# A change to a kernel

A Trainium2 kernel in raw Bass. Each change is traced through the code before it is run; then its result is given, and at the end why.

## The inputs

From the reference program:

~~~python
kernel_name = 'mk_hybrid_d1_jaxref_r8_8c681b'
~~~

The reference program's inputs, by name, type and shape:

~~~text
L0_attn_a_x: float32 [16, 256, 128]
L0_attn_a_gamma: float32 [1, 1, 128]
L0_attn_a_beta: float32 [1, 1, 128]
L0_attn_a_w_qkv: float32 [128, 384]
L0_attn_a_w_out: float32 [128, 128]
L0_attn_a_b_out: float32 [128]
L0_attn_b_w_qkv: float32 [384, 128]
L0_attn_b_b_qkv: float32 [384]
L0_attn_b_w_o: float32 [128, 128]
L0_attn_b_b_o: float32 [128]
L0_attn_b_w_iq: float32 [256, 128]
L0_attn_b_b_iq: float32 [256]
L0_attn_b_w_ik: float32 [64, 128]
L0_attn_b_b_ik: float32 [64]
L0_attn_b_w_iw: float32 [4, 128]
L0_attn_b_b_iw: float32 [4]
L0_ffn_Wr: float32 [128, 8]
L0_ffn_br: float32 [8]
L0_ffn_W1: float32 [8, 128, 512]
L0_ffn_b1: float32 [8, 512]
L0_ffn_W2: float32 [8, 512, 128]
L0_ffn_b2: float32 [8, 128]
~~~

## The kernel

This version passes the check below. Parts that the changes do not touch are left out, as marked.

~~~python
from contextlib import ExitStack
import numpy as np
import concourse.bass as bass
from concourse import mybir
F32 = mybir.dt.float32
BF16 = mybir.dt.bfloat16
I32 = mybir.dt.int32
U32 = mybir.dt.uint32
ALU = mybir.AluOpType
ACT = mybir.ActivationFunctionType
AX = mybir.AxisListType
P = 128
B, S, D = 16, 256, 128
C = S // P
T = B * C
TOKENS = B * S
HEADS, DIM_HEAD = 4, 32
IDX_HEADS, IDX_DIM, TOP_K = 4, 64, 32
E, F = 8, 512
FC = F // P
NT = T + E - 1
GROUP_STEPS = {0: 1, 2: 2, 4: 3}
TURN, HEAD = 6, 8
TE_LEN = 48
EARLY = 24
EPS = 1e-5
ROW = 2 * D + 1
NEG = -3.0e38
KEEP_ROUTE, KEEP_GATHER = 32, 60
MAGIC = 1.5 * 2.0**30
W1_AT, B1_AT, B2_AT, W2_AT = 0, F, F + FC, F + FC + D
W1_LEN, W_LEN = W2_AT, W2_AT + F
CONSTS = [("ident", P), ("blocks", P), ("ones", P), ("below", P), ("cos", S), ("sin", S), ("jth", TE_LEN),
          ("down", E), ("keep", E * T), ("step", E), ("part", 1)]
FIRST = 3 * P
CONST_AT, CONST_LEN = {}, 0
# ... lines 37 to 43 left out
    cos, sin = np.cos(ang).T, np.sin(ang).T
# ... lines 45 to 60 left out
    def __init__(self, base, unroll=1, turn=0):
        self.base, self.unroll, self.turn = base, unroll, turn
    def item(self, lag):
        return self.base - lag + self.unroll * self.turn
    def slot(self, lag, ring):
        return (self.base - lag) % ring
    def lap(self, lag, ring):
        return (self.base - lag) // ring + self.unroll // ring * self.turn
    def on(self, lag, items):
        return not isinstance(self.turn, int) or 0 <= self.base - lag < items
def steps(eng, items, lag, head, unroll, ahead=0):
    turns = (items - ahead - head) // unroll
    for s in range(head):
        yield Step(s)
    with eng.Fori(0, turns) as turn:
        for k in range(unroll):
            yield Step(head + k, unroll, turn)
    for s in range(head + turns * unroll, items + lag):
        yield Step(s)
def after(eng, sem, count):
    if not isinstance(count, int) or count > 0:
        eng.wait_ge(sem, count)
def alone(eng, sem, count, passed):
    if not isinstance(count, int) or count > 0:
        eng.wait_ge(sem, count)
        eng.sem_inc(passed, 1)
def build(nc, x, w_attn, w_idx, w_experts, b1_cols, b2, w_router, cols, b_out, b_o, b_iw, b_r, consts, out):
    with ExitStack() as ctx:
        def sb(name, shape, dt=F32):
            return ctx.enter_context(nc.sbuf_tensor(name, shape, dt))
        def sem(name):
            return ctx.enter_context(nc.semaphore(name))
        def sems(name, n):
            return [sem(f"{name}{i}") for i in range(n)]
        bank = [ctx.enter_context(nc.psum_tensor(f"bank{i}", [P, 512], F32)) for i in range(8)]
        rows_dram = [nc.dram_tensor(f"rows{i}", [TOKENS, ROW], F32, kind="Internal").ap() for i in range(2)]
        x2_dram = nc.dram_tensor("x2", [TOKENS, D], F32, kind="Internal").ap()
        X = sb("X", [P, T, D])
        cst = sb("cst", [P, CONST_LEN])
        WE = sb("WE", [P, E, W_LEN])
        WA = sb("WA", [P, 4 * D])
        WR = sb("WR", [P, E])
        COL = sb("COL", [P, 10])
        WB = sb("WB", [P, 10 * D])
        WVO = sb("WVO", [P, D])
        bout_bc = sb("bout_bc", [P, D])
        bo_bc = sb("bo_bc", [P, D])
        bv_bc = sb("bv_bc", [P, D])
        bv_rep = sb("bv_rep", [P, P])
        rowc = sb("rowc", [1, C * IDX_HEADS])
# ... lines 111 to 116 left out
        xf = [sb(f"xf{i}", [P, C, D]) for i in range(2)]
        xfT = [sb(f"xfT{i}", [P, S]) for i in range(2)]
# ... lines 119 to 122 left out
        logits = sb("logits", [P, T, E])
        def const(name):
            a, b = CONST_AT[name]
            return cst[:, a:b]
        ident, ones = const("ident"), const("ones")
# ... lines 128 to 174 left out
        G_RING = 6
# ... lines 176 to 189 left out
        qk = [big[:, i * 4 * S:(i + 1) * 4 * S].rearrange("p (k s) -> p k s", k=4) for i in range(2)]
        qr = [sb(f"qr{i}", [P, 2, S]) for i in range(2)]
        iq = [sb(f"iq{i}", [P, 2, S]) for i in range(2)]
        ik = [sb(f"ik{i}", [P, S]) for i in range(2)]
# ... lines 194 to 201 left out
        lg = [sb(f"lg{i}", [P, C, S]) for i in range(2)]
# ... lines 203 to 205 left out
        pinv = sb("pinv", [P, C])
# ... lines 207 to 213 left out
        a_ctx, a_cm, a_einv, a_G, a_Gs = sem("a_ctx"), sem("a_cm"), sem("a_einv"), sem("a_G"), sem("a_Gs")
        a_H, a_Hs, a_out, a_xres, a_pt = sem("a_H"), sem("a_Hs"), sem("a_out"), sem("a_xres"), sem("a_pt")
        c_half = sem("c_half")
        tails = []
        for n in "ab":
            tails.append({k: sem(f"{n}t_{k}") for k in
                          ("x", "st", "mv", "ve", "rs", "xf", "T", "xfT", "R", "lg")} | {
                          "store": sems(f"{n}t_store", 2), "rest": sem(f"{n}t_rest")})
        rt = {k: sem(f"r_{k}") for k in ("v", "sub", "exp", "exp0", "gate", "rank", "tot", "tab", "tiles", "part", "col", "slots",
                                        "inv", "idx", "te", "mask")}
        ffns = [{k: sem(f"f{n}_{k}") for k in
                 ("T", "xgT", "w1", "H", "hA", "hV", "Y", "gm", "yb", "y")} | {
                 "g": sems(f"f{n}_g", G_RING), "s": sems(f"f{n}_s", G_RING)} for n in range(2)]
        b_ = {k: sem(f"b_{k}") for k in
              ("wvo", "row", "vo", "iwe", "st", "mv", "ve", "rs", "nb", "xb", "T", "xbT", "pj", "pje", "rp", "qr",
               "idx", "rel", "prt", "hs", "s1", "wk", "v", "pen", "S", "ttr", "exp", "PT", "prT", "PV",
               "pinv", "xo")} | {"x": sems("b_x", 2)}
        def xrows(dram, b, lo, hi):
            return dram[bass.ds(b * S, S), lo:hi].rearrange("(c p) d -> p c d", p=P)
        def tiles(b):
            return bass.ds(b * C, C)
        def loaded(engine, table, at, count, top):
            _, values = nc.values_load_multi_w_load_instructions(
                table[0:1, bass.ds(at, count)], engines=(engine,), min_val=0, max_val=top,
                skip_runtime_bounds_check_because="they were clamped when they were written")
            return values
        def incidences(eng, lag):
            yield from (Step(s) for s in range(HEAD))
            with eng.Fori(0, (T - HEAD) // TURN) as turn:
                for k in range(TURN):
                    yield Step(HEAD + k, TURN, turn)
            yield from (Step(s) for s in range(T, NT + lag))
        def opens(st, lag):
            return (st.base - HEAD) % TURN == 0 or st.base == lag or st.base == T
        block = ctx.enter_context(nc.Block())
        @block.sync
        def _(sp):
            per = T // 4
            for g in range(4):
                sp.dma_start(X[:, g * per:(g + 1) * per, :],
                             x[g * per * P:(g + 1) * per * P, :].rearrange("(c p) d -> p c d", p=P)).then_inc(ld_x[g], 16)
                if g == 0:
                    sp.dma_start(cst[:, 0:FIRST], consts[:, 0:FIRST]).then_inc(ld_c, 16)
                    sp.dma_start(COL[:, :], cols).then_inc(ld_c, 16)
                    sp.dma_start(WA[:, :], w_attn).then_inc(ld_c, 16)
            sp.dma_start(bout_bc[:, :], b_out.partition_broadcast(P)).then_inc(ld_w, 16)
            sp.dma_start(cst[:, FIRST:], consts[:, FIRST:]).then_inc(ld_wb, 16)
            sp.dma_start(WR[:, :], w_router).then_inc(ld_w, 16)
            for c in range(C):
                sp.dma_start(rowc[:, c * IDX_HEADS:(c + 1) * IDX_HEADS], b_iw).then_inc(ld_w, 16)
            sp.dma_start(br_bc[:, :], b_r.rearrange("a e -> (a e)").partition_broadcast(P)).then_inc(ld_w, 16)
            sp.dma_start(WB[:, :], w_idx).then_inc(ld_wb, 16)
            sp.dma_start(bo_bc[:, :], b_o.partition_broadcast(P)).then_inc(ld_wb, 16)
            sp.dma_start(WE[:, :, W1_AT:B1_AT], w_experts[:, :, 0:F]).then_inc(ld_we, 16)
            sp.dma_start(WE[:, :, B1_AT:B2_AT], b1_cols).then_inc(ld_we, 16)
            sp.dma_start(WE[:, :, B2_AT:W2_AT], b2.partition_broadcast(P)).then_inc(ld_we, 16)
            sp.dma_start(WE[:, :, W2_AT:W_LEN], w_experts[:, :, F:2 * F]).then_inc(ld_we, 16)
            def store_rows(n, st, lag, x_of):
                t, dram = tails[n], rows_dram[n]
                b, r = st.item(lag), st.slot(lag, 2)
                sp.wait_ge(t["xf"], b + 1)
                sp.dma_start(xrows(dram, b, 0, D), xf[r][:, :, :]).then_inc(t["store"][r], 16)
                sp.wait_ge(t["x"], b + 1)
                sp.dma_start(xrows(dram, b, D, 2 * D), x_of(b, r)).then_inc(t["store"][r], 16)
            def store_gates(n):
                for k, (lo, hi) in enumerate(((0, EARLY), (EARLY, T))):
                    sp.wait_ge(rt["gate"], 2 * n + k + 1)
                    sp.dma_start(rows_dram[n][lo * P:hi * P, 2 * D:ROW].rearrange("(c p) d -> p c d", p=P),
                                 gate[:, lo:hi].unsqueeze(2), allow_slow_non_contiguous=True).then_inc(tails[n]["rest"], 16)
            for st in steps(sp, B, 0, 4, 2):
                store_rows(0, st, 0, lambda b, r: X[:, tiles(b), :])
            store_gates(0)
            for st in steps(sp, T, 0, HEAD, TURN):
                j, r = st.item(0), st.slot(0, G_RING)
                sp.wait_ge(ffns[0]["y"], j + E)
                sp.dma_start(x2_dram[bass.ds(j * P, P), :], xg[:, bass.ds(j, 1), D:2 * D].rearrange("p a d -> p (a d)")
                             ).then_inc(ffns[0]["s"][r], 16)
            for st in steps(sp, B, 0, 4, 2):
                store_rows(1, st, 0, lambda b, r: X[:, tiles(b), :])
            store_gates(1)
            for i in range(G_RING):
                sp.wait_ge(ffns[1]["s"][i], 16 * len(range(i, T, G_RING)))
        @block.gpsimd
        def _(pool):
            pool.memset(eps[:, :], EPS)
# ... lines 299 to 302 left out
            per = T // 4
            def deviations(g, lo=0, hi=per):
                cs = slice(g * per + lo, g * per + hi)
                pool.wait_ge(a_var, g + 1)
                pool.tensor_tensor(r1[:, :, cs], v1[:, :, cs], mhalf[:, :, lo:hi], ALU.pow).then_inc(a_pow, 1)
            deviations(0, 0, C)
            deviations(0, C)
            pool.iota(slot_tab[:, :, :], [[-1, P], [0, T]], base=-1, channel_multiplier=0,
                      allow_small_or_imprecise_dtypes=True).then_inc(rt["tab"], 1)
            pool.iota(tile_tab[:, :, :], [[1, T], [0, T]], base=0, channel_multiplier=0,
                      allow_small_or_imprecise_dtypes=True).then_inc(rt["tab"], 1)
            pool.iota(col128[:, :], [[P, T]], base=0, channel_multiplier=0,
                      allow_small_or_imprecise_dtypes=True).then_inc(rt["tab"], 1)
            def rstd(t, vpe, mv, rs, b, r):
                pool.wait_ge(t["mv"], b + 1)
                after(pool, t["rs"], b)
                pool.tensor_tensor(vpe[:, :], mv[r][:, :, 1], eps[:, 0:C], ALU.add).then_inc(t["ve"], 1)
                pool.wait_ge(t["ve"], b + 1)
                after(pool, t["xf"] if "xf" in t else t["xb"], b - 1)
                pool.tensor_tensor(rs[r][:, :], vpe[:, :], mhalf[:, 0, 0:C], ALU.pow).then_inc(t["rs"], 1)
            for st in steps(pool, B, 3, 7, 4, ahead=1):
                if st.base in GROUP_STEPS and st.on(-1, B):
# ... lines 325 to 352 left out
            def gather_x(b):
                r = b % 2
                after(pool, b_["x"][r], 16 * C * (b // 2))
                for c in range(C):
                    t = b * C + c
                    pool.indirect_dma_start(X[:, t, :], None, x2_dram,
                                            bass.IndirectOffsetOnAxis(ap=pidx[:, t:t + 1], axis=0)
                                            ).then_inc(b_["x"][r], 16)
            def inverse_std(u):
                r = u % 2
                lo, hi = (0 if u + 2 < B else C), (2 * C if u >= 2 else C)
                pool.wait_ge(b_["mv"], u + 3)
                after(pool, b_["xb"], min(u + 1, B))
                after(pool, tails[1]["xf"], u - 3)
                pool.tensor_tensor(vpe2[r][:, lo:hi], mv2[r][:, lo:hi, 1], eps[:, lo:hi], ALU.add).then_inc(b_["ve"], 1)
                pool.wait_ge(b_["ve"], u + 3)
                pool.tensor_tensor(rs2[r][:, lo:hi], vpe2[r][:, lo:hi], mhalf[:, 0, lo:hi], ALU.pow).then_inc(b_["rs"], 1)
            def add_heads(b, r, c):
                pool.wait_ge(b_["prt"], C * b + c + 1)
                after(pool, b_["s1"], C * (b - 1))
                pool.tensor_tensor(head_sum[r][:, c, :], part[r][:, c, 0, :], part[r][:, c, 1, :],
                                   ALU.add).then_inc(b_["hs"], 1)
# ... lines 375 to 379 left out
            inverse_std(-2)
            gather_x(2)
            inverse_std(-1)
            for s in range(B + 2):
                b, r = s, s % 2
                if b < B:
                    pool.wait_ge(b_["pje"], 8 * b + 7)
                    pool.tensor_tensor(qk[r][:, 0:2, :], qk[r][:, 0:2, :], const("cos").unsqueeze(1).to_broadcast([P, 2, S]),
                                       ALU.mult).then_inc(b_["rp"], 1)
                    pool.tensor_tensor(qk[r][:, 2:4, :], qk[r][:, 2:4, :], const("sin").unsqueeze(1).to_broadcast([P, 2, S]),
                                       ALU.mult).then_inc(b_["rp"], 1)
                    add_heads(b, r, 0)
                    pool.wait_ge(b_["rp"], 2 * (b + 1))
                    after(pool, b_["S"], C * (b - 1))
                    pool.tensor_tensor(qr[r][:, :, :], qk[r][:, 0:2, :], qk[r][:, 2:4, :], ALU.add).then_inc(b_["qr"], 1)
                    add_heads(b, r, 1)
                inverse_std(s)
                if b < B:
                    pool.wait_ge(b_["xb"], b + 1)
                    pool.tensor_tensor(X[:, b * C:(b + 1) * C, :], X[:, b * C:(b + 1) * C, :],
                                       bo_bc[:, :].unsqueeze(1).to_broadcast([P, C, D]), ALU.add).then_inc(b_["xo"], 1)
                if b + 3 < B:
                    gather_x(b + 3)
            experts_pool(1)
        @block.tensor
        def _(pe):
            def router(n, b, r, where):
                t = tails[n]
                pe.wait_ge(t["xfT"], b + 1)
                after(pe, t["lg"], b)
                for c in range(C):
                    mm = pe.matmul(where[:, c * E:(c + 1) * E], xfT[r][:, c * P:(c + 1) * P], WR[:, :], start=True, stop=True)
                mm.then_inc(t["R"], 1)
            def keep_clock(count, where):
                for i in range(count):
                    pe.transpose(where, ident, ident)
            def turn_xf(n, b, r, where):
                t = tails[n]
                pe.wait_ge(t["xf"], b + 1)
                after(pe, t["xfT"], b)
                after(pe, t["lg"], b)
                for c in range(C):
                    mm = pe.transpose(where[:, c * P:(c + 1) * P], xf[r][:, c, :], ident)
                mm.then_inc(t["T"], 1)
            pe.wait_ge(ld_c, 48)
            for st in steps(pe, B, 6, 7, 4, ahead=1):
# ... lines 426 to 457 left out
                if st.on(2, B):
                    p, q = st.item(2), st.slot(2, 2)
                    pe.wait_ge(a_Gs, p + 1)
                    after(pe, a_Hs, p)
                    pe.matmul(bank[7][:, 0:D], WA[:, 0:D], Gs[q][:, :], start=True, stop=True).then_inc(a_H, 1)
                if st.on(5, B):
                    turn_xf(0, st.item(5), st.slot(5, 2), bank[6])
# ... lines 465 to 480 left out
            def route_tensor(n):
                pe.wait_ge(rt["rank"], n + 1)
                pe.matmul(bank[0][:, 0:E], const("below"), incl[:, :, T - 1], start=True, stop=True)
                pe.matmul(bank[0][:, E:2 * E], ones, incl[:, :, T - 1], start=True, stop=True).then_inc(rt["tot"], 1)
                if n == 0:
                    pe.wait_ge(ld_wb, 48)
                    pe.wait_ge(b_["row"], 1)
                    pe.matmul(bank[3][:, 0:D], bv_rep[:, :], WB[:, 7 * D:8 * D], start=True, stop=True)
                    pe.matmul(bank[4][:, 0:D], WB[:, 8 * D:9 * D], WB[:, 7 * D:8 * D], start=True, stop=True).then_inc(b_["wvo"], 1)
                keep_clock(KEEP_ROUTE, bank[2][:, 0:P])
                pe.wait_ge(rt["part"], n + 1)
                pe.wait_ge(rt["col"], n + 1)
                for c in range(T):
                    if c % (T // 2) == 0:
                        pe.wait_ge(rt["slots"], 2 * n + c // (T // 2) + 1)
# ... lines 496 to 538 left out
            pe.wait_ge(ffns[0]["y"], NT)
            pe.wait_ge(b_["vo"], 2)
            keep_clock(KEEP_GATHER, bank[4][:, 0:P])
            for st in steps(pe, B, 4, 6, 2, ahead=1):
                def project(pair):
                    b, r = st.item(0), st.slot(0, 2)
                    after(pe, b_["pje"], 8 * b + 2 * (pair - 1))
                    for i in (2 * pair, 2 * pair + 1):
                        to = bank[2 + pair % 2][:, i % 2 * S:(i % 2 + 1) * S]
                        if i < 7:
                            mm = pe.matmul(to, WB[:, i * D:(i + 1) * D], xbT[r][:, :], start=True, stop=True)
                        else:
                            for c in range(C):
                                mm = pe.matmul(to[:, c * D:(c + 1) * D], xbT[r][:, c * P:(c + 1) * P], WVO[:, :],
                                               start=True, stop=True)
                    mm.then_inc(b_["pj"], 1)
                def turn_probabilities(b, r, c):
                    pe.wait_ge(b_["exp"], C * b + c + 1)
                    for k in range(C):
                        mm = pe.transpose(bank[4][:, c * S + k * P:c * S + (k + 1) * P], pr[r][:, c, k * P:(k + 1) * P], ident)
                    return mm
                def index_scores(c):
                    b, r = st.item(0), st.slot(0, 2)
                    for h in range(IDX_HEADS):
                        lo = IDX_DIM * (h % 2)
                        if h < 2:
                            after(pe, b_["rel"], 2 * (C * b + c - 1) + h + 1)
                        mm = pe.matmul(bank[h % 2][:, h // 2 * S:(h // 2 + 1) * S],
                                       iq[r][lo:lo + IDX_DIM, h // 2, c * P:(c + 1) * P], ik[r][lo:lo + IDX_DIM, :],
                                       start=True, stop=True)
                        if h >= 2:
                            mm.then_inc(b_["idx"], 1)
# ... lines 571 to 579 left out
                    after(pe, tails[1]["x"], min(st.item(3) + 1, B) if st.base >= B else st.item(3) + 1)
                    router(1, st.item(4), st.slot(4, 2), bank[7][:, S:S + C * E])
                if st.on(0, B):
                    pe.wait_ge(b_["xbT"], st.item(0) + 1)
                    project(0)
                    project(1)
                    project(2)
                if st.on(2, B):
                    b, r = st.item(2), st.slot(2, 2)
                    after(pe, b_["prT"], b)
                    turn_probabilities(b, r, 0)
                if st.on(0, B):
                    project(3)
                if st.on(2, B):
                    turn_probabilities(b, r, 1).then_inc(b_["PT"], 1)
                if st.on(0, B):
                    b, r = st.item(0), st.slot(0, 2)
                    pe.matmul(bank[5][:, S:S + C * IDX_HEADS], ones[0:1, :], rowc[:, 0:C * IDX_HEADS], start=True, stop=False)
                    for c in range(C):
                        mm = pe.matmul(bank[5][:, S + c * IDX_HEADS:S + (c + 1) * IDX_HEADS], xbT[r][:, c * P:(c + 1) * P],
                                       WB[:, 9 * D:9 * D + IDX_HEADS], start=False, stop=(c == C - 1))
                    mm.then_inc(b_["pj"], 1)
                if st.on(2, B):
                    b, r = st.item(2), st.slot(2, 2)
                    pe.wait_ge(b_["prT"], b + 1)
                    after(pe, tails[1]["x"], b)
                    after(pe, tails[1]["lg"], b - 1)
                    for c in range(C):
                        for k in range(C):
                            mm = pe.matmul(bank[7][:, c * D:(c + 1) * D], prT[r][:, c, k * P:(k + 1) * P], vb[r][:, k, :],
                                           start=(k == 0), stop=(k == C - 1))
                        mm.then_inc(b_["PV"], 1)
                if st.on(0, B):
                    index_scores(0)
                if st.on(1, B):
                    b, r = st.item(1), st.slot(1, 2)
                    pe.wait_ge(b_["qr"], b + 1)
                    after(pe, b_["ttr"], C * b)
                    for c in range(C):
                        pe.matmul(bank[6][:, c * S:(c + 1) * S], qr[r][:, 0, c * P:(c + 1) * P], qr[r][:, 1, :],
                                  start=True, stop=True).then_inc(b_["S"], 1)
                if st.on(3, B):
                    pe.wait_ge(b_["iwe"], st.item(0) + 1 if st.on(0, B) else B)
                    turn_xf(1, st.item(3), st.slot(3, 2), bank[5][:, 0:S])
                if st.on(0, B):
# ... lines 625 to 628 left out
        def _(act):
            def xf_out(n, b, r, where):
                t = tails[n]
                act.wait_ge(t["T"], b + 1)
                after(act, t["R"], b - 1)
                act.activation(xfT[r][:, :], where, ACT.Copy).then_inc(t["xfT"], 1)
            def logits_out(n, b, where):
                t = tails[n]
                act.wait_ge(t["R"], b + 1)
                act.activation(logits[:, tiles(b), :], where.rearrange("p (c e) -> p c e", c=C), ACT.Copy).then_inc(t["lg"], 1)
            act.preload_act_table(ACT.Exp)
            act.wait_ge(rt["tab"], 1)
            act.activation(exp0[:, :], zero[:, :], ACT.Exp).then_inc(rt["exp0"], 1)
            act.wait_ge(ld_c, 48)
            for st in steps(act, B, 6, 7, 4, ahead=1):
# ... lines 644 to 650 left out
                if st.on(1, B):
                    p, q = st.item(1), st.slot(1, 2)
                    act.wait_ge(a_ekT, p + 1)
                    after(act, a_ctx, p - 1)
                    act.activation(ek[q][:, :, :], bank[5][:, 0:S].rearrange("p (c d) -> p c d", c=C), ACT.Copy).then_inc(a_ek, 1)
                if st.on(6, B):
                    logits_out(0, st.item(6), bank[6][:, S:S + C * E])
                if st.on(1, B):
                    p, q = st.item(1), st.slot(1, 2)
                    act.wait_ge(a_coef, 4 if st.base > 5 else p // 4 + 1)
                    after(act, tails[0]["x"], p - 1)
                    for c in range(C):
# ... lines 663 to 666 left out
                if st.on(2, B):
                    p, q = st.item(2), st.slot(2, 2)
                    act.wait_ge(a_H, p + 1)
                    after(act, a_out, p - 1)
                    act.activation(Hs[q][:, :], bank[7][:, 0:D], ACT.Copy).then_inc(a_Hs, 1)
                if st.on(0, B):
                    act.wait_ge(a_kneg, b + 1)
# ... lines 674 to 677 left out
                    act.wait_ge(a_V, b + 1)
                    after(act, a_ctx, b - 1)
                    act.activation(va[r][:, :, :], bank[1][:, 0:S].rearrange("p (c d) -> p c d", c=C),
                                   ACT.Copy).then_inc(a_va, 1)
                if st.on(5, B):
                    xf_out(0, st.item(5), st.slot(5, 2), bank[6][:, 0:S])
            act.activation(bv_rep[:, :], ones, ACT.Copy, scale=COL[:, 9:10]).then_inc(b_["row"], 1)
            def route_exp(n, k):
                lo, hi = ((0, EARLY), (EARLY, T))[k]
                act.wait_ge(rt["sub"], 2 * n + k + 1)
                act.activation(r_b[:, lo:hi, :], r_a[:, lo:hi, :], ACT.Exp).then_inc(rt["exp"], 1)
            def route_scalar(n):
                if n == 0:
                    act.wait_ge(b_["wvo"], 1)
                    act.activation(bv_bc[:, :], bank[3][:, 0:D], ACT.Copy).then_inc(b_["row"], 1)
                    act.activation(WVO[:, :], bank[4][:, 0:D], ACT.Copy).then_inc(b_["vo"], 1)
                act.wait_ge(rt["tiles"], n + 1)
                act.activation(oneh_tile[:, 0, :, :], is_tile[:, :, :], ACT.Copy, scale=const("part")).then_inc(rt["part"], 1)
            def experts_scalar(n):
                f = ffns[n]
# ... lines 698 to 700 left out
                for st in incidences(act, 1):
# ... lines 702 to 707 left out
                    if st.on(0, NT):
                        j, r = st.item(0), st.slot(0, 2)
                        after(act, f["y"], j - 2)
                        act.activation(w1[st.slot(0, 3)][:, :], WE[:, bass.ds(expert[st.base], 1), 0:W1_LEN
                                                                  ].rearrange("p a w -> p (a w)"), ACT.Copy).then_inc(f["w1"], 1)
                    if st.on(0, T):
                        act.wait_ge(f["T"], j + 1)
                        act.activation(xgT[:, bass.ds(j, 1), :].rearrange("p a d -> p (a d)"), bank[6 + r][:, 0:P],
                                       ACT.Copy).then_inc(f["xgT"], 1)
                    if st.on(1, NT):
                        j, r = st.item(1), st.slot(1, 2)
# ... lines 719 to 729 left out
            def normalise_b(st, lag):
                b, r = st.item(lag), st.slot(lag, 2)
                act.wait_ge(b_["nb"], b + 1)
                after(act, b_["T"], b - 1)
                for c in range(C):
                    at = bass.ds(b * C + c, 1)
                    ins = act.activation(xb[r][:, c, :], X[:, at, :].rearrange("p a d -> p (a d)"), ACT.Identity,
                                         scale=rs2[r][:, c:c + 1], bias=nb[r][:, c:c + 1])
                ins.then_inc(b_["xb"], 1)
            def turned(b, r):
                act.wait_ge(b_["T"], b + 1)
                after(act, b_["idx"], 2 * C * (b - 1))
                act.activation(xbT[r][:, :], bank[5][:, 0:S], ACT.Copy).then_inc(b_["xbT"], 1)
            normalise_b(Step(0), 0)
            turned(0, 0)
            for st in steps(act, B, 4, 6, 2, ahead=1):
                b, r = st.item(0), st.slot(0, 2)
                def projected(pair):
                    act.wait_ge(b_["pj"], 5 * b + pair + 1)
                    for i in (2 * pair, 2 * pair + 1):
                        src = bank[2 + pair % 2][:, i % 2 * S:(i % 2 + 1) * S]
                        if i == 3:
                            after(act, b_["qr"], b - 1)
                        if i < 7:
                            dst = iq[r][:, i, :] if i < 2 else ik[r][:, :] if i == 2 else qk[r][:, (0, 2, 1, 3)[i - 3], :]
                            act.activation(dst, src, ACT.Identity, bias=COL[:, 2 + i:3 + i]).then_inc(b_["pje"], 1)
                        else:
                            after(act, b_["PV"], C * (b - 1))
                            act.activation(vb[r][:, :, :], src.rearrange("p (c d) -> p c d", c=C), ACT.Copy).then_inc(b_["pje"], 1)
                if st.on(0, B):
                    projected(0)
# ... lines 761 to 765 left out
                        after(act, b_["pinv"], p - 1)
                        act.activation(pr[q][:, c, :], lg[q][:, c, :], ACT.Exp, bias=lmin[q][:, c:c + 1], scale=-1.0,
                                       accum_out=psm[q][:, c:c + 1]).then_inc(b_["exp"], 1)
                if st.on(4, B):
                    logits_out(1, st.item(4), bank[7][:, S:S + C * E])
                if st.on(0, B):
                    projected(2)
                if st.on(2, B):
                    act.wait_ge(b_["PT"], p + 1)
                    after(act, b_["PV"], C * (p - 1))
                    act.activation(prT[q][:, :, :], bank[4][:, :].rearrange("p (c k) -> p c k", c=C), ACT.Copy).then_inc(b_["prT"], 1)
                if st.on(0, B):
                    projected(3)
                    act.wait_ge(b_["pj"], 5 * (b + 1))
                    after(act, b_["wk"], C * (b - 1))
                    act.activation(iw[r][:, :, :],
                                   bank[5][:, S:S + C * IDX_HEADS].rearrange("p (c h) -> p c h", c=C),
                                   ACT.Copy).then_inc(b_["iwe"], 1)
                if st.on(-1, B):
                    normalise_b(st, -1)
# ... lines 786 to 818 left out
            def stats(t, x_of, stat, mv, b, r, free, count):
                spread(t, x_of, stat)
                aggregate(t, stat, mv, b, r, free, count)
            def spread(t, x_of, stat):
                for c in range(C):
                    ins = dve.bn_stats(stat[:, c, :], x_of(c))
                ins.then_inc(t["st"], 1)
            def aggregate(t, stat, mv, b, r, free, count):
                alone(dve, t["st"], b + 1, passed["dve"])
                alone(dve, free, count, passed["dve"])
                for c in range(C):
                    ins = dve.bn_aggr(mv[r][:, c, :], stat[:, c, :])
                ins.then_inc(t["mv"], 1)
            def normalise(t, key, x_of, dst, mv, rs, b, r):
                dve.wait_ge(t["rs"], b + 1)
                dve.wait_ge(t["mv"], b + 1)
                for c in range(C):
                    ins = dve.tensor_scalar(dst[:, c, :], x_of(c), mv[r][:, c, 0:1], rs[r][:, c:c + 1],
                                            ALU.subtract, ALU.mult)
                ins.then_inc(t[key], 1)
            def one_tile(b, c):
                return X[:, bass.ds(b * C + c, 1), :].rearrange("p a d -> p (a d)")
            per = T // 4
            def coefficients(g):
                cs = slice(g * per, (g + 1) * per)
                dve.wait_ge(a_pow, g + 2)
                dve.tensor_scalar(xs[:, 0, cs], r1[:, 0, cs], 1.0, None, ALU.add)
                dve.scalar_tensor_tensor(xs[:, 1, cs], mv1[:, cs, 0], -1.0, r1[:, 0, cs], ALU.mult, ALU.mult).then_inc(a_coef, 1)
# ... lines 847 to 859 left out
            def twice_normal(b, r):
                after(dve, a_T, b - 1)
                for c in range(C):
                    at = bass.ds(b * C + c, 1)
                    ins = dve.tensor_scalar(xa[r][:, c, :], one_tile(b, c), mv1[:, at, 0], r1[:, 1, at],
                                            ALU.subtract, ALU.mult)
                ins.then_inc(a_xa, 1)
            links = [0]
            def link(ins):
                links[0] += 1
                ins.then_inc(rt["v"], 1)
                dve.wait_ge(rt["v"], links[0])
            v = lambda k: r_m[:, k, :]
            def route_differences(n, k):
                lo, hi = ((0, EARLY), (EARLY, T))[k]
                every = lambda a: a[:, lo:hi].unsqueeze(2).to_broadcast([P, hi - lo, E])
                dve.wait_ge(tails[n]["lg"], hi // C)
                link(dve.tensor_tensor(r_a[:, lo:hi, :], logits[:, lo:hi, :],
                                       br_bc[:, :].unsqueeze(1).to_broadcast([P, hi - lo, E]), ALU.add))
                link(dve.tensor_reduce(v(0)[:, lo:hi], r_a[:, lo:hi, :], AX.X, ALU.max))
                dve.tensor_tensor(r_a[:, lo:hi, :], r_a[:, lo:hi, :], every(v(0)), ALU.subtract).then_inc(rt["sub"], 1)
            def route_choices(n, k):
                lo, hi = ((0, EARLY), (EARLY, T))[k]
                every = lambda a: a[:, lo:hi].unsqueeze(2).to_broadcast([P, hi - lo, E])
                dve.wait_ge(rt["exp"], 2 * n + k + 1)
                link(dve.scalar_tensor_tensor(r_c[:, lo:hi, :], r_b[:, lo:hi, :], exp0[:, :],
                                              const("down").unsqueeze(1).to_broadcast([P, hi - lo, E]), ALU.is_equal, ALU.mult))
                link(dve.tensor_reduce(v(1)[:, lo:hi], r_c[:, lo:hi, :], AX.X, ALU.max))
                link(dve.tensor_tensor(oh[:, :, lo:hi].rearrange("p e t -> p t e"), r_c[:, lo:hi, :], every(v(1)), ALU.is_equal))
            def route_gates(n, k):
                lo, hi = ((0, EARLY), (EARLY, T))[k]
                link(dve.tensor_reduce(v(2)[:, lo:hi], r_b[:, lo:hi, :], AX.X, ALU.add))
                after(dve, tails[0]["rest"], 32 * n)
                dve.reciprocal(gate[:, lo:hi], v(2)[:, lo:hi]).then_inc(rt["gate"], 1)
# ... lines 894 to 933 left out
                    normalise(tails[0], "xf", lambda c: one_tile(n, c), xf[m], mv3, rs3, n, m)
# ... lines 935 to 963 left out
                                  ALU.is_equal).then_inc(rt["tiles"], 1)
                link(dve.scalar_tensor_tensor(place[:, :], v(4), MAGIC, v(3), ALU.subtract, ALU.subtract))
                dve.wait_ge(rt["tiles"], n + 1)
# ... lines 967 to 1032 left out
            def spread_x2(st):
                b, r = st.item(-2), st.slot(-2, 2)
                alone(dve, b_["x"][r], 16 * C * (st.lap(-2, 2) + 1), passed["dve"])
                alone(dve, b_["mv"], b, passed["dve"])
                for c in range(C):
                    dve.bn_stats(stat2[:, c, :], one_tile(b, c)).then_inc(b_["st"], 1)
            def spread_x3(st):
                b = st.item(2)
                alone(dve, tails[1]["x"], b + 1, passed["dve"])
                for c in range(C):
                    dve.bn_stats(stat2[:, C + c, :], one_tile(b, c)).then_inc(tails[1]["st"], 1)
            def aggregate_both(st):
                u, r = st.item(0), st.slot(0, 2)
                after(dve, tails[1]["xf"], u - 3)
                if st.on(-2, B):
                    alone(dve, b_["st"], C * (u + 3), passed["dve"])
                if st.on(2, B):
                    alone(dve, tails[1]["st"], C * (u - 1), passed["dve"])
                for c in range(2 * C):
                    if st.on(-2, B) if c < C else st.on(2, B):
                        ins = dve.bn_aggr(mv2[r][:, c, :], stat2[:, c, :])
                ins.then_inc(b_["mv"], 1)
            def shifts(st, lag):
                b, r = st.item(lag), st.slot(lag, 2)
                dve.wait_ge(b_["rs"], b + 1)
                after(dve, b_["xb"], b - 1)
                dve.scalar_tensor_tensor(nb[r][:, :], mv2[r][:, 0:C, 0], -1.0, rs2[r][:, 0:C],
                                         ALU.mult, ALU.mult).then_inc(b_["nb"], 1)
            def attended(st):
                b, r = st.item(2), st.slot(2, 2)
                dve.wait_ge(b_["exp"], C * (b + 1))
                after(dve, tails[1]["x"], b)
                dve.reciprocal(pinv[:, :], psm[r][:, :]).then_inc(b_["pinv"], 1)
                dve.wait_ge(b_["pinv"], b + 1)
                dve.wait_ge(b_["PV"], C * (b + 1))
                dve.wait_ge(b_["xo"], b + 1)
                for c in range(C):
                    ins = dve.scalar_tensor_tensor(one_tile(b, c), bank[7][:, c * D:(c + 1) * D], pinv[:, c:c + 1],
                                                   one_tile(b, c), ALU.mult, ALU.add)
                ins.then_inc(tails[1]["x"], 1)
            def xf_b(st):
                b, r = st.item(3), st.slot(3, 2)
                after(dve, tails[1]["T"], b - 1)
                after(dve, tails[1]["store"][r], 32 * st.lap(3, 2))
                dve.wait_ge(b_["rs"], b + 5)
                u = (st.base - 1) % 2
                for c in range(C):
                    ins = dve.tensor_scalar(xf[r][:, c, :], one_tile(b, c), mv2[u][:, C + c, 0:1], rs2[u][:, C + c:C + c + 1],
                                            ALU.subtract, ALU.mult)
                ins.then_inc(tails[1]["xf"], 1)
# ... lines 1083 to 1087 left out
                def add_third(c):
                    dve.wait_ge(b_["hs"], C * b + c + 1)
                    dve.scalar_tensor_tensor(wk[r][:, c, :], rel[r][:, c, 2, :], iw[r][:, c, 2:3], head_sum[r][:, c, :],
                                             ALU.mult, ALU.add).then_inc(b_["s1"], 1)
                def add_fourth(c):
                    dve.wait_ge(b_["s1"], C * b + c + 1)
                    dve.scalar_tensor_tensor(wk[r][:, c, :], rel[r][:, c, 3, :], iw[r][:, c, 3:4], wk[r][:, c, :],
                                             ALU.mult, ALU.add).then_inc(b_["wk"], 1)
                def mask_logits(c):
                    alone(dve, b_["pen"], C * p + c + 1, passed["dve"])
                    alone(dve, b_["S"], C * p + c + 1, passed["dve"])
                    alone(dve, b_["PT"], p - 1, passed["dve"])
                    dve.tensor_tensor_reduce(lg[q][:, c, :], bank[6][:, c * S:(c + 1) * S], pen[:, c, :], -scale, 3.0e38,
                                             ALU.add, ALU.min, lmin[q][:, c:c + 1]).then_inc(b_["ttr"], 1)
# ... lines 1102 to 1148 left out
def kernel(**inputs):
    import concourse.bacc as bacc
    from concourse.bass_utils import run_bass_kernel_spmd
    a = {k: np.asarray(v) for k, v in inputs.items()}
    def row(v):
        return np.ascontiguousarray(v).reshape(1, -1)
    w = a["L0_attn_a_w_qkv"]
    w_attn = np.concatenate([w[:, :D].T, w[:, D:2 * D], w[:, 2 * D:], a["L0_attn_a_w_out"]], axis=1)
    wt = a["L0_attn_b_w_qkv"].T
    other = np.r_[D // 2:D, 0:D // 2]
    wiq, wik = a["L0_attn_b_w_iq"].T, a["L0_attn_b_w_ik"].T
    wiw = np.zeros((D, D), np.float32)
    wiw[:, :IDX_HEADS] = a["L0_attn_b_w_iw"].T
    w_idx = np.concatenate([wiq, wik, wik, wt[:, :D], wt[:, :D][:, other], wt[:, D:2 * D], wt[:, D:2 * D][:, other],
                            a["L0_attn_b_w_o"].T, a["L0_attn_b_w_qkv"][2 * D:], wiw], axis=1)
    bq, bk, bv = np.split(a["L0_attn_b_b_qkv"], 3)
    biq, bik = a["L0_attn_b_b_iq"], a["L0_attn_b_b_ik"]
    cols = np.stack([a["L0_attn_a_gamma"].reshape(D), a["L0_attn_a_beta"].reshape(D), biq[:D], biq[D:],
                     np.concatenate([bik, bik]), bq, bq[other], bk, bk[other], bv], axis=1)
    w1 = a["L0_ffn_W1"].transpose(1, 0, 2)
    w2 = a["L0_ffn_W2"].reshape(E, FC, P, D).transpose(2, 0, 1, 3).reshape(P, E, F)
    arrays = {
        "x": a["L0_attn_a_x"].reshape(TOKENS, D),
        "w_attn": w_attn,
        "w_idx": w_idx,
# ... lines 1174 to 1186 left out
    aps = {k: nc.dram_tensor(k, v.shape, mybir.dt.from_np(v.dtype), kind="ExternalInput").ap() for k, v in arrays.items()}
    out = nc.dram_tensor("out", (TOKENS, D), F32, kind="ExternalOutput").ap()
# ... lines 1189 to 1192 left out
~~~

## The check

Each version is built for the chip and then run in the instruction-level simulator with its race detector on. The run must end, and the outputs must be finite and agree with the reference within bounds. A version can fail by a data race, a semaphore race, a deadlock, NaN or inf, wrong values, a read of memory that it has not written, or a refusal by the build. The simulator fills memory that was never written with NaN and refuses most reads of bytes that still belong to an earlier tile.

## Change 1, to the kernel above

~~~diff
--- before.py
+++ after.py
@@ -100,8 +100,8 @@
         WE = sb("WE", [P, E, W_LEN])
         WA = sb("WA", [P, 4 * D])
         WR = sb("WR", [P, E])
-        COL = sb("COL", [P, 10])
-        WB = sb("WB", [P, 10 * D])
+        COL = sb("COL", [P, 8])
+        WB = sb("WB", [P, 8 * D])
         WVO = sb("WVO", [P, D])
         bout_bc = sb("bout_bc", [P, D])
         bo_bc = sb("bo_bc", [P, D])
@@ -217,7 +217,7 @@
         tails = []
         for n in "ab":
             tails.append({k: sem(f"{n}t_{k}") for k in
-                          ("x", "st", "mv", "ve", "rs", "xf", "T", "xfT", "R", "lg")} | {
+                          ("x", "st", "xf", "T", "xfT", "R", "lg") + (("mv", "ve", "rs") if n == "a" else ())} | {
                           "store": sems(f"{n}t_store", 2), "rest": sem(f"{n}t_rest")})
         rt = {k: sem(f"r_{k}") for k in ("v", "sub", "exp", "exp0", "gate", "rank", "tot", "tab", "tiles", "part", "col", "slots",
                                         "inv", "idx", "te", "mask")}
@@ -227,7 +227,7 @@
         b_ = {k: sem(f"b_{k}") for k in
               ("wvo", "row", "vo", "iwe", "st", "mv", "ve", "rs", "nb", "xb", "T", "xbT", "pj", "pje", "rp", "qr",
                "idx", "rel", "prt", "hs", "s1", "wk", "v", "pen", "S", "ttr", "exp", "PT", "prT", "PV",
-               "pinv", "xo")} | {"x": sems("b_x", 2)}
+               "pinv", "xo")} | {"x": sems("b_x", 2), "turn": sems("b_turn", 2)}
         def xrows(dram, b, lo, hi):
             return dram[bass.ds(b * S, S), lo:hi].rearrange("(c p) d -> p c d", p=P)
         def tiles(b):
@@ -288,8 +288,18 @@
                 sp.wait_ge(ffns[0]["y"], j + E)
                 sp.dma_start(x2_dram[bass.ds(j * P, P), :], xg[:, bass.ds(j, 1), D:2 * D].rearrange("p a d -> p (a d)")
                              ).then_inc(ffns[0]["s"][r], 16)
-            for st in steps(sp, B, 0, 4, 2):
-                store_rows(1, st, 0, lambda b, r: X[:, tiles(b), :])
+            def turn_halves(st):
+                b, r = st.item(0), st.slot(0, 2)
+                sp.wait_ge(b_["pje"], 6 * b + 5)
+                after(sp, b_["qr"], b - 1)
+                for lo in (0, P // 2):
+                    hi = P // 2 - lo
+                    sp.dma_start(qk[r][lo:lo + P // 2, 2:4, :], qk[r][hi:hi + P // 2, 0:2, :]).then_inc(b_["turn"][r], 16)
+            for st in (Step(s) for s in range(B + 4)):
+                if st.on(0, B):
+                    turn_halves(st)
+                if st.on(4, B):
+                    store_rows(1, st, 4, lambda b, r: X[:, tiles(b), :])
             store_gates(1)
             for i in range(G_RING):
                 sp.wait_ge(ffns[1]["s"][i], 16 * len(range(i, T, G_RING)))
@@ -383,15 +393,16 @@
             for s in range(B + 2):
                 b, r = s, s % 2
                 if b < B:
-                    pool.wait_ge(b_["pje"], 8 * b + 7)
-                    pool.tensor_tensor(qk[r][:, 0:2, :], qk[r][:, 0:2, :], const("cos").unsqueeze(1).to_broadcast([P, 2, S]),
+                    pool.wait_ge(b_["pje"], 6 * b + 5)
+                    after(pool, b_["S"], C * (b - 1))
+                    pool.tensor_tensor(qr[r][:, :, :], qk[r][:, 0:2, :], const("cos").unsqueeze(1).to_broadcast([P, 2, S]),
                                        ALU.mult).then_inc(b_["rp"], 1)
+                    pool.wait_ge(b_["turn"][r], 32 * (b // 2 + 1))
                     pool.tensor_tensor(qk[r][:, 2:4, :], qk[r][:, 2:4, :], const("sin").unsqueeze(1).to_broadcast([P, 2, S]),
                                        ALU.mult).then_inc(b_["rp"], 1)
                     add_heads(b, r, 0)
                     pool.wait_ge(b_["rp"], 2 * (b + 1))
-                    after(pool, b_["S"], C * (b - 1))
-                    pool.tensor_tensor(qr[r][:, :, :], qk[r][:, 0:2, :], qk[r][:, 2:4, :], ALU.add).then_inc(b_["qr"], 1)
+                    pool.tensor_tensor(qr[r][:, :, :], qr[r][:, :, :], qk[r][:, 2:4, :], ALU.add).then_inc(b_["qr"], 1)
                     add_heads(b, r, 1)
                 inverse_std(s)
                 if b < B:
@@ -485,8 +496,8 @@
                 if n == 0:
                     pe.wait_ge(ld_wb, 48)
                     pe.wait_ge(b_["row"], 1)
-                    pe.matmul(bank[3][:, 0:D], bv_rep[:, :], WB[:, 7 * D:8 * D], start=True, stop=True)
-                    pe.matmul(bank[4][:, 0:D], WB[:, 8 * D:9 * D], WB[:, 7 * D:8 * D], start=True, stop=True).then_inc(b_["wvo"], 1)
+                    pe.matmul(bank[3][:, 0:D], bv_rep[:, :], WB[:, 5 * D:6 * D], start=True, stop=True)
+                    pe.matmul(bank[4][:, 0:D], WB[:, 6 * D:7 * D], WB[:, 5 * D:6 * D], start=True, stop=True).then_inc(b_["wvo"], 1)
                 keep_clock(KEEP_ROUTE, bank[2][:, 0:P])
                 pe.wait_ge(rt["part"], n + 1)
                 pe.wait_ge(rt["col"], n + 1)
@@ -542,10 +553,10 @@
             for st in steps(pe, B, 4, 6, 2, ahead=1):
                 def project(pair):
                     b, r = st.item(0), st.slot(0, 2)
-                    after(pe, b_["pje"], 8 * b + 2 * (pair - 1))
+                    after(pe, b_["pje"], 6 * b + 2 * (pair - 1))
                     for i in (2 * pair, 2 * pair + 1):
-                        to = bank[2 + pair % 2][:, i % 2 * S:(i % 2 + 1) * S]
-                        if i < 7:
+                        to = bank[2 + (3 * st.slot(0, 2) + pair) % 2][:, i % 2 * S:(i % 2 + 1) * S]
+                        if i < 5:
                             mm = pe.matmul(to, WB[:, i * D:(i + 1) * D], xbT[r][:, :], start=True, stop=True)
                         else:
                             for c in range(C):
@@ -583,13 +594,12 @@
                     pe.wait_ge(b_["xbT"], st.item(0) + 1)
                     project(0)
                     project(1)
-                    project(2)
                 if st.on(2, B):
                     b, r = st.item(2), st.slot(2, 2)
                     after(pe, b_["prT"], b)
                     turn_probabilities(b, r, 0)
                 if st.on(0, B):
-                    project(3)
+                    project(2)
                 if st.on(2, B):
                     turn_probabilities(b, r, 1).then_inc(b_["PT"], 1)
                 if st.on(0, B):
@@ -597,7 +607,7 @@
                     pe.matmul(bank[5][:, S:S + C * IDX_HEADS], ones[0:1, :], rowc[:, 0:C * IDX_HEADS], start=True, stop=False)
                     for c in range(C):
                         mm = pe.matmul(bank[5][:, S + c * IDX_HEADS:S + (c + 1) * IDX_HEADS], xbT[r][:, c * P:(c + 1) * P],
-                                       WB[:, 9 * D:9 * D + IDX_HEADS], start=False, stop=(c == C - 1))
+                                       WB[:, 7 * D:7 * D + IDX_HEADS], start=False, stop=(c == C - 1))
                     mm.then_inc(b_["pj"], 1)
                 if st.on(2, B):
                     b, r = st.item(2), st.slot(2, 2)
@@ -610,6 +620,7 @@
                                            start=(k == 0), stop=(k == C - 1))
                         mm.then_inc(b_["PV"], 1)
                 if st.on(0, B):
+                    pe.wait_ge(b_["pje"], 6 * st.item(0) + 3)
                     index_scores(0)
                 if st.on(1, B):
                     b, r = st.item(1), st.slot(1, 2)
@@ -681,7 +692,7 @@
                                    ACT.Copy).then_inc(a_va, 1)
                 if st.on(5, B):
                     xf_out(0, st.item(5), st.slot(5, 2), bank[6][:, 0:S])
-            act.activation(bv_rep[:, :], ones, ACT.Copy, scale=COL[:, 9:10]).then_inc(b_["row"], 1)
+            act.activation(bv_rep[:, :], ones, ACT.Copy, scale=COL[:, 7:8]).then_inc(b_["row"], 1)
             def route_exp(n, k):
                 lo, hi = ((0, EARLY), (EARLY, T))[k]
                 act.wait_ge(rt["sub"], 2 * n + k + 1)
@@ -745,13 +756,13 @@
             for st in steps(act, B, 4, 6, 2, ahead=1):
                 b, r = st.item(0), st.slot(0, 2)
                 def projected(pair):
-                    act.wait_ge(b_["pj"], 5 * b + pair + 1)
+                    act.wait_ge(b_["pj"], 4 * b + pair + 1)
                     for i in (2 * pair, 2 * pair + 1):
-                        src = bank[2 + pair % 2][:, i % 2 * S:(i % 2 + 1) * S]
+                        src = bank[2 + (3 * r + pair) % 2][:, i % 2 * S:(i % 2 + 1) * S]
                         if i == 3:
-                            after(act, b_["qr"], b - 1)
-                        if i < 7:
-                            dst = iq[r][:, i, :] if i < 2 else ik[r][:, :] if i == 2 else qk[r][:, (0, 2, 1, 3)[i - 3], :]
+                            after(act, b_["rp"], 2 * (b - 1))
+                        if i < 5:
+                            dst = iq[r][:, i, :] if i < 2 else ik[r][:, :] if i == 2 else qk[r][:, i - 3, :]
                             act.activation(dst, src, ACT.Identity, bias=COL[:, 2 + i:3 + i]).then_inc(b_["pje"], 1)
                         else:
                             after(act, b_["PV"], C * (b - 1))
@@ -775,8 +786,7 @@
                     after(act, b_["PV"], C * (p - 1))
                     act.activation(prT[q][:, :, :], bank[4][:, :].rearrange("p (c k) -> p c k", c=C), ACT.Copy).then_inc(b_["prT"], 1)
                 if st.on(0, B):
-                    projected(3)
-                    act.wait_ge(b_["pj"], 5 * (b + 1))
+                    act.wait_ge(b_["pj"], 4 * (b + 1))
                     after(act, b_["wk"], C * (b - 1))
                     act.activation(iw[r][:, :, :],
                                    bank[5][:, S:S + C * IDX_HEADS].rearrange("p (c h) -> p c h", c=C),
@@ -1155,16 +1165,14 @@
     w = a["L0_attn_a_w_qkv"]
     w_attn = np.concatenate([w[:, :D].T, w[:, D:2 * D], w[:, 2 * D:], a["L0_attn_a_w_out"]], axis=1)
     wt = a["L0_attn_b_w_qkv"].T
-    other = np.r_[D // 2:D, 0:D // 2]
     wiq, wik = a["L0_attn_b_w_iq"].T, a["L0_attn_b_w_ik"].T
     wiw = np.zeros((D, D), np.float32)
     wiw[:, :IDX_HEADS] = a["L0_attn_b_w_iw"].T
-    w_idx = np.concatenate([wiq, wik, wik, wt[:, :D], wt[:, :D][:, other], wt[:, D:2 * D], wt[:, D:2 * D][:, other],
-                            a["L0_attn_b_w_o"].T, a["L0_attn_b_w_qkv"][2 * D:], wiw], axis=1)
+    w_idx = np.concatenate([wiq, wik, wik, wt[:, :D], wt[:, D:2 * D], a["L0_attn_b_w_o"].T, a["L0_attn_b_w_qkv"][2 * D:], wiw], axis=1)
     bq, bk, bv = np.split(a["L0_attn_b_b_qkv"], 3)
     biq, bik = a["L0_attn_b_b_iq"], a["L0_attn_b_b_ik"]
     cols = np.stack([a["L0_attn_a_gamma"].reshape(D), a["L0_attn_a_beta"].reshape(D), biq[:D], biq[D:],
-                     np.concatenate([bik, bik]), bq, bq[other], bk, bk[other], bv], axis=1)
+                     np.concatenate([bik, bik]), bq, bk, bv], axis=1)
     w1 = a["L0_ffn_W1"].transpose(1, 0, 2)
     w2 = a["L0_ffn_W2"].reshape(E, FC, P, D).transpose(2, 0, 1, 3).reshape(P, E, F)
     arrays = {
~~~

### Trace

1. The diff, in order.
- COL shrinks 10→8 columns, WB 10D→8D.
- Tails "b" loses semaphores mv, ve, rs. `b_` gains `turn` (2).
- SP: the layer-b store loop becomes 20 unrolled steps, with `turn_halves` (two SBUF→SBUF DMAs on qk[r]) and the store at lag 4.
- Pool: the cos product goes to qr, the sin product waits on turn, and the add is in place on qr. The pje count is 6b+5.
- route_tensor: WB columns 7,8→5,6.
- PE project: 6 pje per item, bank parity 3·slot+pair, V at i=5, project(3) gone, iw columns at 7D, added wait pje ≥ 6b+3.
- ACT: COL 9→7, pj 4 per item, i==3 waits on rp, i<5 are biased outputs, projected(3) gone.
- Host: w_idx and cols lose the swapped copies.

2. Do the host columns match? w_idx is now wiq (2D, i=0,1), wik twice (D, i=2), q (3), k (4), w_o (5), v (6), wiw (7), which is 8D. cols is gamma, beta, biq ×2, bik, bq (5), bk (6), bv (7). `COL[:, 2 + i:3 + i]` gives 5 and 6 for i=3,4. These match. The old `other` swapped halves of 128. The DMA copies partitions 64:128 to 0:64 and back, into k=2:4, giving the same values as before.

3. Are banks 2 and 3 safe? The global pair is g=3b+pair. For b=0 the banks are 2,3,2; for b=1, `3*1+pair` gives 3,2,3; b=2 gives 2,3,2. The previous user of a bank is g-2, drained at pje 2(g-1)=6b+2(pair-1), exactly the wait in `project`. ACT's src uses the same parity. Closed.

4. Is the turn DMA ordered? SP waits pje ≥ 6b+5, so i=0..4 are done and qk[r] 0:2 is written. `after(sp, b_["qr"], b - 1)` covers the add of item b-2, the last reader of 2:4. Pool waits turn[r] ≥ 32(b//2+1): 32 for b=0 and b=1, 64 for b=2, and 256 for b=15. These are full totals, and the next DMA pair on the slot comes after the add of b, so counts from two items do not mix. This agrees with the Trainium skill, DMA page, where only the full increment means landed data.

5. Can ACT overwrite qk 0:2 while the DMA or the cos product reads it? `after(act, b_["rp"], 2 * (b - 1))` needs both products of b-2, and the sin product follows Pool's turn wait. Closed. qr[r] is overwritten by the cos product only after S ≥ C(b-1), and the add waits rp ≥ 2(b+1).

6. Does index_scores read ik too early? project(2) only ensures 6b+2. The added `pe.wait_ge(b_["pje"], 6 * st.item(0) + 3)` covers i=2.

7. Can SP form a cycle? At SP step s, turn(s) precedes store(s-4). xf_b(s-3) in DVE step s waits for store(s-5), which is SP step s-1 and needs pje of s-1. That points backwards only, so SP closes no loop of its own.

8. Removed tails semaphores: the printed uses for n=1 are x, st, xf, T, store, lg and rest. `xf_b` waits on `b_["rs"]`. Uses in left-out lines cannot be traced.

9. What went with projected(3)? V was i=7 there, and that call stood after the prT activation. V is now i=5, in projected(2). The printed ACT order in one step is: projected(0), (left-out lines), the exp activations, logits_out, `projected(2)`, then for st.on(2): wait PT, `prT[q]` activation with `then_inc(b_["prT"], 1)`, then the iw evacuation. No hunk touches the `projected(2)` line or moves it past prT.

10. Question: does the vb guard reach work that ACT has not yet issued? For i=5 the code has `after(act, b_["PV"], C * (b - 1))`. With C=2:
- b=0: count -2, no wait.
- b=1: count 0, no wait.
- b=2: PV ≥ 2.

PV gets C increments per item, so 2 means item 0's PV is finished.

11. Where is PV of item 0 issued? On PE, under `if st.on(2, B)`, it belongs to step 2: `b = st.item(2)` = 0, with `pe.wait_ge(b_["prT"], b + 1)`, so prT ≥ 1. The first prT increment is ACT's at step 2, p=0, after projected(2). ACT at step 2 is held in projected(2), i=5, on PV ≥ 2. Thus ACT waits for PE's PV(0), and PE's PV(0) waits for ACT's prT(0), which lies later in ACT's own stream.

12. Can anything else supply either count? `b_["prT"]` is incremented only beside the prT activation, which needs PT ≥ 1 and stands after. `b_["PV"]` is incremented only by the PV matmuls. Both are in the head (base 2 < 6), so no loop arithmetic is involved. Before the change, project(3)'s V evacuation came after prT, so the same PV wait was reachable. In general at item b the wait wants PV(b-2), of PE step b, which needs prT(b-2), of ACT step b.

13. Do the left-out ACT lines matter (after projected(0))? They may hold projected(1) and the start of the exp block, but they cannot move the printed prT block ahead of projected(2). Does PE reach the point? project(2) at b=2 waits pje ≥ 14, given by projected(0) of item 2; the transposes wait on exp, issued before projected(2). PE then stops at the prT wait. ACT's i=4 evacuation passes and i=5 stops.

14. Weighing: addressing, banks, the DMA handoff and rp counts close. The ACT/PE cycle at step 2 is met on every schedule, with no data-dependent way out. No race was found ahead of it. The forecast is a deadlock: ACT on PV ≥ 2 in `projected(2)` against PE on prT ≥ 1.

Verdict before the run: it deadlocks (chance of passing: 3 in 100).

### Result

The version deadlocked.

~~~text
DeadlockException: Deadlock detected!
simulate(): machine quiescent with 23 timeline(s) still parked — deadlock:
  Core 0: PE waits for ACT, ACT waits for PE.
  The program has branches, so an instruction said to be still to come may never run.
  Core 0: PE is stuck at I-4253 (Matmult, kernel.py:619): b_prT (Sem247) is 0 and must be >= 1. ACT I-8104 (Activation, kernel.py:787) would add 1, but comes 1 instruction after I-8102, where ACT is stuck; 9 more instructions would add to it.
  Core 0: ACT is stuck at I-8102 (Activation, kernel.py:769): b_PV (Sem248) is 0 and must be >= 2. PE I-4254 (Matmult, kernel.py:619) would add 1, but comes 1 instruction after I-4253, where PE is stuck; 19 more instructions would add to it.
  Core 0: DVE is stuck at I-10922 (EventSemaphore, just before kernel.py:1080): b_PV (Sem248) is 0 and must be >= 2. PE I-4254 (Matmult, kernel.py:619) would add 1, but comes 1 
~~~

## Trying a fix

Steps 10 to 13 found this fault: I-8102 is item 2's V copy, held with b_PV at 0 of 2; I-4253 is PV of item 0, held with b_prT at 0 of 1. `projected(2)` must follow the prT copy, as `projected(3)` did.

~~~diff
--- before.py
+++ after.py
@@ -780,6 +780,4 @@
                 if st.on(4, B):
                     logits_out(1, st.item(4), bank[7][:, S:S + C * E])
-                if st.on(0, B):
-                    projected(2)
                 if st.on(2, B):
                     act.wait_ge(b_["PT"], p + 1)
@@ -787,4 +785,5 @@
                     act.activation(prT[q][:, :, :], bank[4][:, :].rearrange("p (c k) -> p c k", c=C), ACT.Copy).then_inc(b_["prT"], 1)
                 if st.on(0, B):
+                    projected(2)
                     act.wait_ge(b_["pj"], 4 * (b + 1))
                     after(act, b_["wk"], C * (b - 1))
~~~

PE reaches PT with only pje 6b+2, which `projected(0)` gives, so prT and then PV(b-2) can run before the V copy waits. The order of pje counts stays. The k copy moves behind PT as well, but it already followed the exponentials of b-2. What remains is a second fault behind the deadlock, such as the turn DMAs against an earlier user of `big` in left-out lines; a pass is likely. Chance of passing: 85 in 100.

The patched version passed the check.

The run confirms that the reordered ACT stream ends with correct values in the simulator; it was not run on a chip. The patch cures the cycle and keeps the guard on `vb[r]`. It orders more than V needs: the k evacuation, i=4, now also follows the PT wait and the `prT` copy, so the turn DMAs and Pool's products can start only after them. Moving V alone would leave the k copy ahead of the PT wait.

## Why change 1 failed

The deciding rule comes from the code: an engine's wait cannot be met when the increment it needs stands behind another engine's wait for a later instruction of the first engine's stream. Before the change, V was i=7 in `projected(3)`, which stood behind the `prT` activation. The Trainium skill, debugging hangs, lists an unsatisfiable set of semaphore waits as a cause of hangs, so a chip would hang too (not run).

The trace in hindsight. The forecast was right. Steps 9 to 11 decided it, and step 12 closed the other suppliers of both counts. Recounting gives 8D columns in `w_idx`, six pje per item, pje ≥ 14 for item 2's `project(2)`, and turn totals of 32 and 256. One statement is false: step 8's list of the printed uses for n=1 omits xfT and R, which `router(1, ...)`, `turn_xf(1, ...)` and `logits_out(1, ...)` use; the change keeps both names, so the forecast does not depend on it. Step 8 left the tail semaphores in unprinted lines open; that the patched version built and passed settles that no missing name stops it. The patched version keeps the bank parity, the turn DMA, the rp counts and the added pje wait, so its pass supports steps 2 to 7 in the simulator, not on a chip.

To carry over. When a change renumbers the work inside a shared helper and drops one of its calls, check where each guarded piece now falls in its engine's order: a wait that stood behind an increment may now stand before it, while the other engine needs that increment first.
